# Reordered start-up and last pair: per-half mixing casts, product-major projections, and bank-by-bank projection, expert update and store at the end

A Trainium2 kernel in raw Bass, reviewed for correctness before it was run.

## The reference

~~~python
import numpy as np
import jax
import jax.numpy as jnp
def _softmax(x, axis=-1):
    return jax.nn.softmax(x, axis=axis)
def _gelu(x):
    return jax.nn.gelu(x, approximate=True)
def _silu(x):
    return jax.nn.silu(x)
def _sigmoid(x):
    return jax.nn.sigmoid(x)
def _layernorm(x, axis=-1, eps=1e-05):
    m = jnp.mean(x, axis=axis, keepdims=True)
    v = jnp.var(x, axis=axis, keepdims=True)
    return (x - m) / jnp.sqrt(v + eps)
def _scatter_add(tgt, idx, src, axis=0):
    return tgt.at[idx].add(src)
def _segment_sum(src, seg, n):
    return jax.ops.segment_sum(src, seg, n)
kernel_name = 'mk_adaln_ffn_d1_seqx_r4_e3015e'
def setup_inputs(seed: int=0):
    np.random.seed(seed)
    _w = jnp.asarray
    def _rec_inputs():
        import jax
        import jax.numpy as jnp
        _rk = jax.random.key(seed)
        x = -7.109e-05 + 0.9999 * jax.random.normal(jax.random.fold_in(_rk, 1), (64, 64, 1024), jnp.float32)
        _lenS = 64 - jax.random.randint(jax.random.fold_in(_rk, 7), (64,), 0, max(1, 64 // 4) + 1, jnp.int32)
        _lenS2 = 64 - jax.random.randint(jax.random.fold_in(_rk, 8), (64,), 0, max(1, 64 // 4) + 1, jnp.int32)
        itok_B_0_15 = jax.random.randint(jax.random.fold_in(_rk, 11), (64,), 0, 16, jnp.int32)
        return (x, itok_B_0_15)
    x, itok_B_0_15 = _rec_inputs()
    def _L0_cond_setup():
        import jax, jax.numpy as jnp
        import numpy as np
        NUM_CONDITIONS = 16
        IN_CH = 64
        OUT_CH = 64
        B = 64
        T = 1024
        key = jax.random.key(seed)
        k_x, k_w, k_c = jax.random.split(key, 3)
        x = jax.random.normal(k_x, (B, IN_CH, T), dtype=jnp.float32)
        bound = float(np.sqrt(6.0 / IN_CH))
        weights = jax.random.uniform(k_w, (NUM_CONDITIONS, IN_CH, OUT_CH), dtype=jnp.float32, minval=-bound, maxval=bound)
        condition = jax.random.randint(k_c, (B,), 0, NUM_CONDITIONS, dtype=jnp.int64)
        return {'x': x, 'weights': weights, 'condition': condition}
    _L0_cond_all = _L0_cond_setup()
    _L0_cond_in = {k: v for k, v in _L0_cond_all.items() if k in ('weights',)}
    del _L0_cond_all
    def _L0_ffn_setup():
        import jax, jax.numpy as jnp
        import numpy as np
        B, S, D_IN, D_OUT = (2, 512, 1024, 1024)
        E, K, R = (8, 2, 16)
        SCALING = 32.0 / 16.0
        key = jax.random.key(seed)
        ks = jax.random.split(key, 6)
        x = jax.random.normal(ks[0], (B, S, D_IN), dtype=jnp.float32)
        gate_w = jax.random.normal(ks[1], (E, D_IN), dtype=jnp.float32) * 0.02
        base_w = jax.random.normal(ks[2], (D_OUT, D_IN), dtype=jnp.float32) * 0.02
        base_b = jax.random.normal(ks[3], (D_OUT,), dtype=jnp.float32) * 0.02
        lora_A = jax.random.normal(ks[4], (E, R, D_IN), dtype=jnp.float32) * 0.02
        lora_B = jax.random.normal(ks[5], (E, D_OUT, R), dtype=jnp.float32) * 0.02
        return {'x': x, 'gate_w': gate_w, 'base_w': base_w, 'base_b': base_b, 'lora_A': lora_A, 'lora_B': lora_B}
    _L0_ffn_all = _L0_ffn_setup()
    _L0_ffn_in = {k: v for k, v in _L0_ffn_all.items() if k in ('gate_w', 'base_w', 'base_b', 'lora_A', 'lora_B')}
    del _L0_ffn_all
    return {'x': x, 'itok_B_0_15': itok_B_0_15, 'L0_cond_weights': _L0_cond_in['weights'], 'L0_ffn_gate_w': _L0_ffn_in['gate_w'], 'L0_ffn_base_w': _L0_ffn_in['base_w'], 'L0_ffn_base_b': _L0_ffn_in['base_b'], 'L0_ffn_lora_A': _L0_ffn_in['lora_A'], 'L0_ffn_lora_B': _L0_ffn_in['lora_B']}
def reference(x, itok_B_0_15, L0_cond_weights, L0_ffn_gate_w, L0_ffn_base_w, L0_ffn_base_b, L0_ffn_lora_A, L0_ffn_lora_B):
    import jax
    import jax.numpy as jnp
    def _L0_cond_ref(x, weights, condition):
        import jax, jax.numpy as jnp
        import numpy as np
        NUM_CONDITIONS = 16
        IN_CH = 64
        OUT_CH = 64
        B = 64
        T = 1024
        W = weights[condition]
        return jnp.einsum('bct,bcd->bdt', x, W)
    def _L0_ffn_ref(x, gate_w, base_w, base_b, lora_A, lora_B):
        import jax, jax.numpy as jnp
        import numpy as np
        B, S, D_IN, D_OUT = (2, 512, 1024, 1024)
        E, K, R = (8, 2, 16)
        SCALING = 32.0 / 16.0
        gate_logits = jnp.einsum('bsd,ed->bse', x, gate_w)
        weights, selected = jax.lax.top_k(gate_logits, K)
        weights = jax.nn.softmax(weights.astype(jnp.float32), axis=2).astype(x.dtype)
        result = jnp.einsum('bsd,od->bso', x, base_w) + base_b
        w_full = jnp.sum(jax.nn.one_hot(selected, E, dtype=x.dtype) * weights[..., None], axis=2)
        low = jnp.einsum('bsd,erd->ebsr', x, lora_A)
        lora_out = jnp.einsum('ebsr,eor,bse->bso', low, lora_B, w_full)
        result = result + SCALING * lora_out
        return result
    x = x + _L0_ffn_ref(_L0_cond_ref(x, L0_cond_weights, itok_B_0_15), L0_ffn_gate_w, L0_ffn_base_w, L0_ffn_base_b, L0_ffn_lora_A, L0_ffn_lora_B)
    return x
_drawn_inputs = setup_inputs
def setup_inputs(seed=0):
    import zlib
    import numpy as np
    out = dict(_drawn_inputs(seed))
    spreads = {}
    factors = {'L0_ffn_base_b': 4.057}
    for name, (base, spread) in spreads.items():
        noise = np.random.default_rng([zlib.crc32(name.encode()), seed]).standard_normal(out[name].shape)
        drawn = base * np.exp(spread * noise) if base else spread * noise
        out[name] = jnp.asarray(drawn.astype(out[name].dtype))
    for name, factor in factors.items():
        out[name] = (out[name] * factor).astype(out[name].dtype)
    return out
~~~

## The kernel before

This version passed the check below.

~~~python
from contextlib import ExitStack
import concourse.bass as bass
from concourse import mybir
ALU = mybir.AluOpType
ACT = mybir.ActivationFunctionType
F32 = mybir.dt.float32
F32R = mybir.dt.float32r
I32 = mybir.dt.int32
U32 = mybir.dt.uint32
AX_X = mybir.AxisListType.X
P = 128
TOP_K = 2
SCALING = 32.0 / 16.0
def adaln_ffn_kernel(
    nc: bass.Bass,
    x: bass.AP,
    condition: bass.AP,
    cond_w: bass.AP,
    proj_w: bass.AP,
    lora_b: bass.AP,
    base_b: bass.AP,
    out: bass.AP,
):
    B, CH, T = x.shape
    O = out.shape[2]
    ER = lora_b.shape[0]
    N = proj_w.shape[1]
    NE = N - O - ER
    RANK = ER // NE
    KT = T // P
    CONDITIONS = cond_w.shape[1] // CH
    PAIRS = B * CH // P
    HALF_K = KT // 2
    assert 2 * CH == P and ER == P and KT % 2 == 0 and PAIRS % 2 == 0 and O % 8 == 0
    BW = (N + 2) // 3 + (N + 2) // 3 % 2
    BANKS = [(0, BW), (BW, 2 * BW), (2 * BW, N)]
    TAIL = O - 2 * BW
    RANKS = (TAIL, TAIL + ER)
    GATES = (TAIL + ER, TAIL + ER + NE)
    STAGES = 4
    x_pairs = x.rearrange("(n two) c t -> n (two c) t", two=2)
    out_pairs = out.rearrange("(n two) c o -> n (two c) o", two=2)
    with ExitStack() as ctx:
        def sb(name, shape, dt):
            return ctx.enter_context(nc.sbuf_tensor(name, shape, dt))
        def sem(name):
            return ctx.enter_context(nc.semaphore(name))
        w_raw = sb("w_raw", [P, STAGES, N], F32)
        w_hi = sb("w_hi", [P, KT, N], F32R)
        w_lo = sb("w_lo", [P, KT, N], F32R)
        lb_raw = sb("lb_raw", [P, O], F32)
        lb_hi = sb("lb_hi", [P, O], F32R)
        lb_lo = sb("lb_lo", [P, O], F32R)
        bias = sb("bias", [P, O], F32)
        cw = sb("cw", [P, cond_w.shape[1]], F32)
        cond_sb = sb("cond_sb", [1, B], I32)
        ident = sb("ident", [P, P], F32)
        earlier = sb("earlier", [P, NE, NE], F32)
        x_sb = sb("x_sb", [P, 2, T], F32)
        w_pair = sb("w_pair", [P, 2, P], F32)
        y_hi = sb("y_hi", [P, 2, KT, P], F32R)
        y_lo = sb("y_lo", [P, 2, KT, P], F32R)
        res = sb("res", [P, 2, O], F32)
        logits_sb = sb("logits_sb", [P, NE], F32)
        top = sb("top", [P, 1], F32)
        below = sb("below", [P, NE], F32)
        exps = sb("exps", [P, NE], F32)
        greater = sb("greater", [P, NE, NE], F32)
        ties = sb("ties", [P, NE, NE], F32)
        rank = sb("rank", [P, NE], F32)
        chosen = sb("chosen", [P, NE], F32)
        sum_exps = sb("sum_exps", [P, 1], F32)
        scale = sb("scale", [P, 1], F32)
        gate = sb("gate", [P, NE], F32)
        low = sb("low", [P, ER], F32)
        lowT_hi = sb("lowT_hi", [P, P], F32R)
        lowT_lo = sb("lowT_lo", [P, P], F32R)
        acc = ctx.enter_context(nc.psum_tensor("acc", [P, 2, 3, 512], F32))
        mixed = ctx.enter_context(nc.psum_tensor("mixed", [P, 2, 512], F32))
        cond_in = sem("cond_in")
        cw_in = sem("cw_in")
        w_in = [sem(f"w_in{i}") for i in range(STAGES)]
        lb_in = sem("lb_in")
        bias_in = sem("bias_in")
        w_hi_ready = sem("w_hi_ready")
        w_ready = sem("w_ready")
        lb_hi_ready = sem("lb_hi_ready")
        lb_ready = sem("lb_ready")
        w_pair_zero = sem("w_pair_zero")
        ident_zero = sem("ident_zero")
        consts_ready = sem("consts_ready")
        x_in = [sem("x_in0"), sem("x_in1")]
        stored = [sem("stored0"), sem("stored1")]
        sel_ready = sem("sel_ready")
        mix_done = sem("mix_done")
        y_hi_ready = sem("y_hi_ready")
        y_ready = sem("y_ready")
        proj_done = sem("proj_done")
        logits_ready = sem("logits_ready")
        top_ready = sem("top_ready")
        below_ready = sem("below_ready")
        exp_ready = sem("exp_ready")
        compared = sem("compared")
        ties_ready = sem("ties_ready")
        ahead_ready = sem("ahead_ready")
        rank_ready = sem("rank_ready")
        chosen_ready = sem("chosen_ready")
        sum_exps_ready = sem("sum_exps_ready")
        scale_ready = sem("scale_ready")
        gate_ready = sem("gate_ready")
        low_ready = sem("low_ready")
        lowT_done = sem("lowT_done")
        lowT_hi_ready = sem("lowT_hi_ready")
        lowT_ready = sem("lowT_ready")
        lora_done = sem("lora_done")
        sum_ready = sem("sum_ready")
        res_ready = sem("res_ready")
        block = ctx.enter_context(nc.Block())
        LOOPS = (PAIRS - 4) // 2
        @block.sync
        def _(sp):
            sp.dma_start(cond_sb[:, :], condition).then_inc(cond_in, 16)
            for half in range(2):
                sp.dma_start(cw[half * CH:(half + 1) * CH, :], cond_w).then_inc(cw_in, 16)
            def load_x(j, c):
                sp.dma_start(x_sb[:, c % 2, :], x_pairs[2 * j + c]).then_inc(x_in[c % 2], 16)
            load_x(0, 0)
            for k in range(KT):
                if k >= STAGES:
                    sp.wait_ge(w_hi_ready, k - STAGES + 1)
                    sp.wait_ge(w_ready, k - STAGES + 1)
                sp.dma_start(w_raw[:, k % STAGES, :], proj_w[k * P:(k + 1) * P, :]).then_inc(w_in[k % STAGES], 16)
                if k == 0:
                    load_x(0, 1)
            sp.dma_start(bias[:, :], base_b.partition_broadcast(P)).then_inc(bias_in, 16)
            sp.dma_start(lb_raw[:, :], lora_b).then_inc(lb_in, 16)
            def step(j, c, first=False, last=False):
                s = 2 * j + c
                if not last:
                    mixed_halves = 2 * s + 2 if type(j) is int else sp.snap(2 * s + 2)
                    sp.wait_ge(sum_ready, s + 1)
                    sp.wait_ge(mix_done, mixed_halves)
                    load_x(j, c + 2)
                if not first:
                    store(j, c - 1)
            def store(j, c):
                sp.wait_ge(res_ready, 2 * j + c + 1)
                sp.dma_start(out_pairs[2 * j + c], res[:, c % 2, :]).then_inc(stored[c % 2], 16)
            step(0, 0, first=True)
            step(0, 1)
            with sp.Fori(0, LOOPS) as j:
                for u in (2, 3):
                    step(j, u)
            for s in (PAIRS - 2, PAIRS - 1):
                step(0, s, last=True)
            store(0, PAIRS - 1)
            for i in range(2):
                sp.wait_ge(stored[i], 16 * (PAIRS // 2))
        @block.gpsimd
        def _(pool):
            nc.gpsimd.memset(w_pair[:, :, :], 0.0).then_inc(w_pair_zero, 1)
            nc.gpsimd.memset(ident[:, :], 0.0).then_inc(ident_zero, 1)
            nc.gpsimd.memset(earlier[:, :, :], 0.0).then_inc(ident_zero, 1)
            pool.wait_ge(ident_zero, 2)
            for e in range(1, NE):
                nc.gpsimd.memset(earlier[:, e, 0:e], 1.0).then_inc(consts_ready, 1)
            nc.gpsimd.affine_select(out=ident[:, :], in_=ident[:, :], compare_op=ALU.not_equal, fill=1.0, base=0,
                                    pattern=[[-1, P]], channel_multiplier=1).then_inc(consts_ready, 1)
            def select(j, c):
                if c >= 2:
                    pool.wait_ge(mix_done, 2 * (2 * j + c) - 2)
                pool.wait_ge(sum_ready, 2 * j + c - 1) if c >= 2 else pool.wait_ge(consts_ready, NE)
                for b in range(2):
                    if b == 1 or c == 1:
                        pool.wait_ge(sel_ready, 2 * (2 * j + c) + b)
                    half = slice(b * CH, (b + 1) * CH)
                    cond = pool.value_load(cond_sb[0:1, bass.ds(4 * j + 2 * c + b, 1)], min_val=0,
                                           max_val=CONDITIONS - 1)
                    nc.gpsimd.tensor_copy(w_pair[half, c % 2, half], cw[half, bass.ds(cond * CH, CH)]) \
                        .then_inc(sel_ready, 1)
            def add_bias(j, c):
                if c >= 2:
                    pool.wait_ge(stored[c % 2], 16 * (j + c // 2))
                pool.wait_ge(x_in[c % 2], 16 * (j + c // 2 + 1))
                pool.wait_ge(sel_ready, 2 * min(PAIRS, 2 * j + c + 2) if type(j) is int else 2 * (2 * j + c + 2))
                nc.gpsimd.tensor_tensor(res[:, c % 2, :], x_sb[:, c % 2, :], bias[:, :], ALU.add).then_inc(sum_ready, 1)
            pool.wait_ge(cond_in, 16)
            pool.wait_ge(cw_in, 32)
            pool.wait_ge(w_pair_zero, 1)
            select(0, 0)
            select(0, 1)
            pool.wait_ge(bias_in, 16)
            add_bias(0, 0)
            select(0, 2)
            add_bias(0, 1)
            select(0, 3)
            with pool.Fori(0, LOOPS) as j:
                for u in (2, 3):
                    add_bias(j, u)
                    select(j, u + 2)
            add_bias(0, PAIRS - 2)
            add_bias(0, PAIRS - 1)
        @block.scalar
        def _(act):
            def y_high(j, c):
                if c >= 2:
                    act.wait_ge(proj_done, 2 * j + c - 1)
                for h in range(2):
                    act.wait_ge(mix_done, 2 * (2 * j + c) + h + 1)
                    nc.scalar.copy(y_hi[:, c % 2, h * HALF_K:(h + 1) * HALF_K, :],
                                   mixed[:, h, :].rearrange("p (k m) -> p k m", m=P)).then_inc(y_hi_ready, 1)
            def gate_exp(j, c):
                act.wait_ge(below_ready, 2 * j + c + 1)
                nc.scalar.activation(exps[:, :], below[:, :], ACT.Exp).then_inc(exp_ready, 1)
            def lowT_high(j, c):
                act.wait_ge(lowT_done, 2 * j + c + 1)
                if c >= 1:
                    act.wait_ge(lora_done, 2 * j + c)
                nc.scalar.copy(lowT_hi[:, :], mixed[:, 0, 0:P]).then_inc(lowT_hi_ready, 1)
            y_high(0, 0)
            for k in range(KT):
                act.wait_ge(w_in[k % STAGES], 16 * (k // STAGES + 1))
                nc.scalar.copy(w_hi[:, k, :], w_raw[:, k % STAGES, :]).then_inc(w_hi_ready, 1)
            act.wait_ge(lb_in, 16)
            nc.scalar.copy(lb_hi[:, :], lb_raw[:, :]).then_inc(lb_hi_ready, 1)
            def step(j, c, first=False, last=False):
                if not first:
                    gate_exp(j, c - 1)
                    lowT_high(j, c - 1)
                if not last:
                    y_high(j, c + 1)
            step(0, 0, first=True)
            step(0, 1)
            with act.Fori(0, LOOPS) as j:
                for u in (2, 3):
                    step(j, u)
            step(0, PAIRS - 2)
            step(0, PAIRS - 1, last=True)
            gate_exp(0, PAIRS - 1)
            lowT_high(0, PAIRS - 1)
        @block.vector
        def _(dve):
            def y_low(j, c):
                for h in range(2):
                    dve.wait_ge(y_hi_ready, 2 * (2 * j + c) + h + 1)
                    ks = slice(h * HALF_K, (h + 1) * HALF_K)
                    nc.vector.tensor_tensor(y_lo[:, c % 2, ks, :], mixed[:, h, :].rearrange("p (k m) -> p k m", m=P),
                                            y_hi[:, c % 2, ks, :].bitcast(F32), ALU.subtract).then_inc(y_ready, 1)
            def gating(j, c):
                n = 2 * j + c + 1
                logits = logits_sb[:, :]
                here = logits.unsqueeze(2).broadcast_to([P, NE, NE])
                other = logits.unsqueeze(1).broadcast_to([P, NE, NE])
                dve.wait_ge(proj_done, n)
                nc.vector.tensor_copy(logits_sb[:, :], acc[:, c % 2, 2, GATES[0]:GATES[1]]).then_inc(logits_ready, 1)
                dve.wait_ge(logits_ready, n)
                nc.vector.reduce_max(top[:, :], logits, AX_X).then_inc(top_ready, 1)
                nc.vector.tensor_tensor(ties[:, :, :], other, here, ALU.is_equal).then_inc(compared, 1)
                dve.wait_ge(top_ready, n)
                nc.vector.tensor_scalar(below[:, :], logits, top[:, :], None, ALU.subtract).then_inc(below_ready, 1)
                nc.vector.tensor_tensor(greater[:, :, :], other, here, ALU.is_gt).then_inc(compared, 1)
                dve.wait_ge(compared, 2 * n)
                nc.vector.tensor_tensor(ties[:, :, :], ties[:, :, :], earlier[:, :, :], ALU.mult) \
                    .then_inc(ties_ready, 1)
                dve.wait_ge(ties_ready, n)
                nc.vector.tensor_tensor(greater[:, :, :], greater[:, :, :], ties[:, :, :], ALU.add) \
                    .then_inc(ahead_ready, 1)
                dve.wait_ge(ahead_ready, n)
                nc.vector.reduce_sum(rank[:, :], greater[:, :, :], AX_X).then_inc(rank_ready, 1)
                dve.wait_ge(rank_ready, n)
                dve.wait_ge(exp_ready, n)
                nc.vector.scalar_tensor_tensor(out=chosen[:, :], in0=rank[:, :], scalar=float(TOP_K), in1=exps[:, :],
                                               op0=ALU.is_lt, op1=ALU.mult).then_inc(chosen_ready, 1)
                dve.wait_ge(chosen_ready, n)
                nc.vector.reduce_sum(sum_exps[:, :], chosen[:, :], AX_X).then_inc(sum_exps_ready, 1)
                dve.wait_ge(sum_exps_ready, n)
                nc.vector.reciprocal(scale[:, :], sum_exps[:, :]).then_inc(scale_ready, 1)
                dve.wait_ge(scale_ready, n)
                nc.vector.tensor_scalar(gate[:, :], chosen[:, :], scale[:, :], SCALING, ALU.mult, ALU.mult) \
                    .then_inc(gate_ready, 1)
                dve.wait_ge(gate_ready, n)
                if c >= 1:
                    dve.wait_ge(lowT_done, n - 1)
                nc.vector.tensor_tensor(low[:, :].rearrange("p (e r) -> p e r", r=RANK),
                                        acc[:, c % 2, 2, RANKS[0]:RANKS[1]].rearrange("p (e r) -> p e r", r=RANK),
                                        gate[:, :].unsqueeze(2).broadcast_to([P, NE, RANK]), ALU.mult) \
                    .then_inc(low_ready, 1)
            def lowT_low(j, c):
                n = 2 * j + c + 1
                dve.wait_ge(lowT_hi_ready, n)
                nc.vector.tensor_tensor(lowT_lo[:, :], mixed[:, 0, 0:P], lowT_hi[:, :].bitcast(F32), ALU.subtract) \
                    .then_inc(lowT_ready, 1)
            def finish(j, c):
                n = 2 * j + c + 1
                dve.wait_ge(lora_done, n)
                dve.wait_ge(sum_ready, n)
                wide = res[:, c % 2, 0:2 * BW].rearrange("p (b m) -> p b m", b=2)
                nc.vector.tensor_tensor(wide, acc[:, c % 2, 0:2, 0:BW], wide, ALU.add)
                tail = res[:, c % 2, 2 * BW:O]
                nc.vector.tensor_tensor(tail, acc[:, c % 2, 2, 0:TAIL], tail, ALU.add).then_inc(res_ready, 1)
            y_low(0, 0)
            for k in range(KT):
                dve.wait_ge(w_hi_ready, k + 1)
                nc.vector.tensor_tensor(w_lo[:, k, :], w_raw[:, k % STAGES, :], w_hi[:, k, :].bitcast(F32),
                                        ALU.subtract).then_inc(w_ready, 1)
            dve.wait_ge(lb_hi_ready, 1)
            nc.vector.tensor_tensor(lb_lo[:, :], lb_raw[:, :], lb_hi[:, :].bitcast(F32), ALU.subtract) \
                .then_inc(lb_ready, 1)
            dve.wait_ge(consts_ready, NE)
            def step(j, c, first=False, last=False):
                if not first:
                    gating(j, c - 1)
                    lowT_low(j, c - 1)
                if not last:
                    y_low(j, c + 1)
                if not first:
                    finish(j, c - 1)
            step(0, 0, first=True)
            step(0, 1)
            with dve.Fori(0, LOOPS) as j:
                for u in (2, 3):
                    step(j, u)
            step(0, PAIRS - 2)
            step(0, PAIRS - 1, last=True)
            gating(0, PAIRS - 1)
            lowT_low(0, PAIRS - 1)
            finish(0, PAIRS - 1)
        @block.tensor
        def _(pe):
            def project(c, k):
                for part, stationary in ((0, y_hi), (1, y_lo)):
                    for b, (lo, hi) in enumerate(BANKS):
                        for moving in (w_hi, w_lo)[:2 - part]:
                            last = nc.tensor.matmul(acc[:, c % 2, b, 0:hi - lo], stationary[:, c % 2, k, :],
                                                    moving[:, k, lo:hi],
                                                    start=(k == 0 and part == 0 and moving is w_hi),
                                                    stop=(k == KT - 1 and part == 1))
                return last
            def mix(j, c, h):
                pair = 2 * j + c
                if h == 0:
                    pe.wait_ge(x_in[c % 2], 16 * (j + c // 2 + 1))
                    pe.wait_ge(sel_ready, 2 * pair + 2)
                for k in range(HALF_K):
                    t = (h * HALF_K + k) * P
                    last = nc.tensor.matmul(mixed[:, h, k * P:(k + 1) * P], x_sb[:, c % 2, t:t + P],
                                            w_pair[:, c % 2, :], start=True, stop=True)
                last.then_inc(mix_done, 1)
            def transpose_low(j, c):
                pe.wait_ge(low_ready, 2 * j + c + 1)
                nc.tensor.transpose(mixed[:, 0, 0:P], low[:, :], ident[:, :]).then_inc(lowT_done, 1)
            def experts(j, c):
                pe.wait_ge(lowT_ready, 2 * j + c + 1)
                for part, stationary in ((0, lowT_hi), (1, lowT_lo)):
                    for b, (lo, hi) in enumerate(BANKS):
                        hi = min(hi, O)
                        for moving in (lb_hi, lb_lo)[:2 - part]:
                            last = nc.tensor.matmul(acc[:, c % 2, b, 0:hi - lo], stationary[:, :], moving[:, lo:hi],
                                                    start=False, stop=(part == 1), skip_group_check=True)
                last.then_inc(lora_done, 1)
            def step(j, c, first=False, last=False):
                s = 2 * j + c
                if c >= 2:
                    pe.wait_ge(res_ready, s - 1)
                for k in range(KT):
                    if k % HALF_K == 0:
                        pe.wait_ge(y_ready, 2 * s + k // HALF_K + 1)
                    if first:
                        pe.wait_ge(w_ready, k + 1)
                    done = project(c, k)
                    if k == KT - 1:
                        done.then_inc(proj_done, 1)
                    if k == 2 and not first:
                        transpose_low(j, c - 1)
                    if k == 3 and not last:
                        if not first:
                            pe.wait_ge(lowT_ready, s)
                        mix(j, c + 1, 0)
                    if k == 4 and not last:
                        mix(j, c + 1, 1)
                    if k == 5 and not first:
                        experts(j, c - 1)
            pe.wait_ge(consts_ready, NE)
            mix(0, 0, 0)
            mix(0, 0, 1)
            step(0, 0, first=True)
            pe.wait_ge(lb_ready, 1)
            step(0, 1)
            with pe.Fori(0, LOOPS) as j:
                for u in (2, 3):
                    step(j, u)
            step(0, PAIRS - 2)
            step(0, PAIRS - 1, last=True)
            transpose_low(0, PAIRS - 1)
            experts(0, PAIRS - 1)
def kernel(**inputs):
    import numpy as np
    import concourse.bacc as bacc
    from concourse.bass_utils import run_bass_kernel_spmd
    x = np.ascontiguousarray(inputs["x"])
    lora_a = np.asarray(inputs["L0_ffn_lora_A"])
    E, R, T = lora_a.shape
    base_w = np.asarray(inputs["L0_ffn_base_w"])
    cond_w = np.asarray(inputs["L0_cond_weights"])
    arrays = {
        "x": x,
        "condition": np.ascontiguousarray(inputs["itok_B_0_15"]).reshape(1, -1),
        "cond_w": np.ascontiguousarray(cond_w.transpose(1, 0, 2)).reshape(cond_w.shape[1], -1),
        "proj_w": np.ascontiguousarray(np.concatenate(
            [base_w, lora_a.reshape(E * R, T), np.asarray(inputs["L0_ffn_gate_w"])]).T),
        "lora_b": np.ascontiguousarray(np.asarray(inputs["L0_ffn_lora_B"]).transpose(0, 2, 1)).reshape(E * R, -1),
        "base_b": np.ascontiguousarray(inputs["L0_ffn_base_b"]),
    }
    nc = bacc.Bacc("TRN2", target_bir_lowering=False, num_devices=1)
    args = [nc.dram_tensor(f"in_{name}", a.shape, mybir.dt.from_np(a.dtype), kind="ExternalInput").ap()
            for name, a in arrays.items()]
    shape = (x.shape[0], x.shape[1], base_w.shape[0])
    out = nc.dram_tensor("out", shape, mybir.dt.float32, kind="ExternalOutput").ap()
    adaln_ffn_kernel(nc, *args, out)
    r = run_bass_kernel_spmd(nc, [{f"in_{name}": a for name, a in arrays.items()}], core_ids=[0])
    return r.results[0]["out"]
~~~

## The change

The change shortens the two ends of the pipeline. At the start, the casts of the first mixed pair are interleaved with the weight splits, and the first projection begins on the high parts as soon as they exist, taking the low parts when they arrive. At the end, the last pair is projected bank by bank with the gate and rank bank first. Its gating then overlaps the projection of bank 0, and the result is added and stored in pieces as the banks complete.

~~~diff
--- before.py
+++ after.py
@@ -129,9 +129,9 @@
                 if k >= STAGES:
                     sp.wait_ge(w_hi_ready, k - STAGES + 1)
                     sp.wait_ge(w_ready, k - STAGES + 1)
                 sp.dma_start(w_raw[:, k % STAGES, :], proj_w[k * P:(k + 1) * P, :]).then_inc(w_in[k % STAGES], 16)
-                if k == 0:
+                if k == 2:
                     load_x(0, 1)
             sp.dma_start(bias[:, :], base_b.partition_broadcast(P)).then_inc(bias_in, 16)
             sp.dma_start(lb_raw[:, :], lora_b).then_inc(lb_in, 16)
             def step(j, c, first=False, last=False):
@@ -152,11 +152,16 @@
                 for u in (2, 3):
                     step(j, u)
             for s in (PAIRS - 2, PAIRS - 1):
                 step(0, s, last=True)
-            store(0, PAIRS - 1)
-            for i in range(2):
-                sp.wait_ge(stored[i], 16 * (PAIRS // 2))
+            last = PAIRS - 1
+            sp.wait_ge(res_ready, PAIRS)
+            sp.dma_start(out_pairs[last, :, 0:BW], res[:, last % 2, 0:BW]).then_inc(stored[last % 2], 16)
+            sp.dma_start(out_pairs[last, :, 2 * BW:O], res[:, last % 2, 2 * BW:O]).then_inc(stored[last % 2], 16)
+            sp.wait_ge(res_ready, PAIRS + 1)
+            sp.dma_start(out_pairs[last, :, BW:2 * BW], res[:, last % 2, BW:2 * BW]).then_inc(stored[last % 2], 16)
+            sp.wait_ge(stored[0], 16 * (PAIRS // 2))
+            sp.wait_ge(stored[1], 16 * (PAIRS // 2 + 2))
         @block.gpsimd
         def _(pool):
             nc.gpsimd.memset(w_pair[:, :, :], 0.0).then_inc(w_pair_zero, 1)
             nc.gpsimd.memset(ident[:, :], 0.0).then_inc(ident_zero, 1)
@@ -201,25 +206,27 @@
             add_bias(0, PAIRS - 2)
             add_bias(0, PAIRS - 1)
         @block.scalar
         def _(act):
-            def y_high(j, c):
+            def y_high(j, c, h):
                 if c >= 2:
                     act.wait_ge(proj_done, 2 * j + c - 1)
-                for h in range(2):
-                    act.wait_ge(mix_done, 2 * (2 * j + c) + h + 1)
-                    nc.scalar.copy(y_hi[:, c % 2, h * HALF_K:(h + 1) * HALF_K, :],
-                                   mixed[:, h, :].rearrange("p (k m) -> p k m", m=P)).then_inc(y_hi_ready, 1)
+                act.wait_ge(mix_done, 2 * (2 * j + c) + h + 1)
+                nc.scalar.copy(y_hi[:, c % 2, h * HALF_K:(h + 1) * HALF_K, :],
+                               mixed[:, h, :].rearrange("p (k m) -> p k m", m=P)).then_inc(y_hi_ready, 1)
             def gate_exp(j, c):
                 act.wait_ge(below_ready, 2 * j + c + 1)
                 nc.scalar.activation(exps[:, :], below[:, :], ACT.Exp).then_inc(exp_ready, 1)
             def lowT_high(j, c):
                 act.wait_ge(lowT_done, 2 * j + c + 1)
                 if c >= 1:
                     act.wait_ge(lora_done, 2 * j + c)
                 nc.scalar.copy(lowT_hi[:, :], mixed[:, 0, 0:P]).then_inc(lowT_hi_ready, 1)
-            y_high(0, 0)
             for k in range(KT):
+                if k == 0:
+                    y_high(0, 0, 0)
+                if k == 1:
+                    y_high(0, 0, 1)
                 act.wait_ge(w_in[k % STAGES], 16 * (k // STAGES + 1))
                 nc.scalar.copy(w_hi[:, k, :], w_raw[:, k % STAGES, :]).then_inc(w_hi_ready, 1)
             act.wait_ge(lb_in, 16)
             nc.scalar.copy(lb_hi[:, :], lb_raw[:, :]).then_inc(lb_hi_ready, 1)
@@ -227,9 +234,10 @@
                 if not first:
                     gate_exp(j, c - 1)
                     lowT_high(j, c - 1)
                 if not last:
-                    y_high(j, c + 1)
+                    y_high(j, c + 1, 0)
+                    y_high(j, c + 1, 1)
             step(0, 0, first=True)
             step(0, 1)
             with act.Fori(0, LOOPS) as j:
                 for u in (2, 3):
@@ -239,14 +247,13 @@
             gate_exp(0, PAIRS - 1)
             lowT_high(0, PAIRS - 1)
         @block.vector
         def _(dve):
-            def y_low(j, c):
-                for h in range(2):
-                    dve.wait_ge(y_hi_ready, 2 * (2 * j + c) + h + 1)
-                    ks = slice(h * HALF_K, (h + 1) * HALF_K)
-                    nc.vector.tensor_tensor(y_lo[:, c % 2, ks, :], mixed[:, h, :].rearrange("p (k m) -> p k m", m=P),
-                                            y_hi[:, c % 2, ks, :].bitcast(F32), ALU.subtract).then_inc(y_ready, 1)
+            def y_low(j, c, h):
+                dve.wait_ge(y_hi_ready, 2 * (2 * j + c) + h + 1)
+                ks = slice(h * HALF_K, (h + 1) * HALF_K)
+                nc.vector.tensor_tensor(y_lo[:, c % 2, ks, :], mixed[:, h, :].rearrange("p (k m) -> p k m", m=P),
+                                        y_hi[:, c % 2, ks, :].bitcast(F32), ALU.subtract).then_inc(y_ready, 1)
             def gating(j, c):
                 n = 2 * j + c + 1
                 logits = logits_sb[:, :]
                 here = logits.unsqueeze(2).broadcast_to([P, NE, NE])
@@ -293,14 +300,22 @@
             def finish(j, c):
                 n = 2 * j + c + 1
                 dve.wait_ge(lora_done, n)
                 dve.wait_ge(sum_ready, n)
-                wide = res[:, c % 2, 0:2 * BW].rearrange("p (b m) -> p b m", b=2)
-                nc.vector.tensor_tensor(wide, acc[:, c % 2, 0:2, 0:BW], wide, ALU.add)
-                tail = res[:, c % 2, 2 * BW:O]
-                nc.vector.tensor_tensor(tail, acc[:, c % 2, 2, 0:TAIL], tail, ALU.add).then_inc(res_ready, 1)
-            y_low(0, 0)
+                add_bank(c, slice(0, 2))
+                add_bank(c, 2).then_inc(res_ready, 1)
+            def add_bank(c, b):
+                if type(b) is slice:
+                    part = res[:, c % 2, 0:2 * BW].rearrange("p (b m) -> p b m", b=2)
+                    return nc.vector.tensor_tensor(part, acc[:, c % 2, b, 0:BW], part, ALU.add)
+                lo, hi = BANKS[b][0], min(BANKS[b][1], O)
+                part = res[:, c % 2, lo:hi]
+                return nc.vector.tensor_tensor(part, acc[:, c % 2, b, 0:hi - lo], part, ALU.add)
             for k in range(KT):
+                if k == 0:
+                    y_low(0, 0, 0)
+                if k == 1:
+                    y_low(0, 0, 1)
                 dve.wait_ge(w_hi_ready, k + 1)
                 nc.vector.tensor_tensor(w_lo[:, k, :], w_raw[:, k % STAGES, :], w_hi[:, k, :].bitcast(F32),
                                         ALU.subtract).then_inc(w_ready, 1)
             dve.wait_ge(lb_hi_ready, 1)
@@ -311,9 +326,10 @@
                 if not first:
                     gating(j, c - 1)
                     lowT_low(j, c - 1)
                 if not last:
-                    y_low(j, c + 1)
+                    y_low(j, c + 1, 0)
+                    y_low(j, c + 1, 1)
                 if not first:
                     finish(j, c - 1)
             step(0, 0, first=True)
             step(0, 1)
@@ -323,20 +339,22 @@
             step(0, PAIRS - 2)
             step(0, PAIRS - 1, last=True)
             gating(0, PAIRS - 1)
             lowT_low(0, PAIRS - 1)
-            finish(0, PAIRS - 1)
+            dve.wait_ge(lora_done, PAIRS)
+            dve.wait_ge(sum_ready, PAIRS)
+            add_bank(PAIRS - 1, 2)
+            add_bank(PAIRS - 1, 0).then_inc(res_ready, 1)
+            dve.wait_ge(lora_done, PAIRS + 1)
+            add_bank(PAIRS - 1, 1).then_inc(res_ready, 1)
         @block.tensor
         def _(pe):
-            def project(c, k):
-                for part, stationary in ((0, y_hi), (1, y_lo)):
-                    for b, (lo, hi) in enumerate(BANKS):
-                        for moving in (w_hi, w_lo)[:2 - part]:
-                            last = nc.tensor.matmul(acc[:, c % 2, b, 0:hi - lo], stationary[:, c % 2, k, :],
-                                                    moving[:, k, lo:hi],
-                                                    start=(k == 0 and part == 0 and moving is w_hi),
-                                                    stop=(k == KT - 1 and part == 1))
-                return last
+            PRODUCTS = [(y_hi, w_hi), (y_hi, w_lo), (y_lo, w_hi)]
+            def project(c, k, b, product):
+                y_part, w_part = PRODUCTS[product]
+                lo, hi = BANKS[b]
+                return nc.tensor.matmul(acc[:, c % 2, b, 0:hi - lo], y_part[:, c % 2, k, :], w_part[:, k, lo:hi],
+                                        start=(k == 0 and product == 0), stop=(k == KT - 1 and product == 2))
             def mix(j, c, h):
                 pair = 2 * j + c
                 if h == 0:
                     pe.wait_ge(x_in[c % 2], 16 * (j + c // 2 + 1))
@@ -348,52 +366,88 @@
                 last.then_inc(mix_done, 1)
             def transpose_low(j, c):
                 pe.wait_ge(low_ready, 2 * j + c + 1)
                 nc.tensor.transpose(mixed[:, 0, 0:P], low[:, :], ident[:, :]).then_inc(lowT_done, 1)
-            def experts(j, c):
-                pe.wait_ge(lowT_ready, 2 * j + c + 1)
-                for part, stationary in ((0, lowT_hi), (1, lowT_lo)):
-                    for b, (lo, hi) in enumerate(BANKS):
-                        hi = min(hi, O)
-                        for moving in (lb_hi, lb_lo)[:2 - part]:
-                            last = nc.tensor.matmul(acc[:, c % 2, b, 0:hi - lo], stationary[:, :], moving[:, lo:hi],
-                                                    start=False, stop=(part == 1), skip_group_check=True)
-                last.then_inc(lora_done, 1)
-            def step(j, c, first=False, last=False):
+            def experts(c, b):
+                lo, hi = BANKS[b][0], min(BANKS[b][1], O)
+                for low_part, lb_part in ((lowT_hi, lb_hi), (lowT_hi, lb_lo), (lowT_lo, lb_hi)):
+                    last = nc.tensor.matmul(acc[:, c % 2, b, 0:hi - lo], low_part[:, :], lb_part[:, lo:hi],
+                                            start=False, stop=(low_part is lowT_lo), skip_group_check=True)
+                return last
+            def first_step():
+                for k in range(KT):
+                    if k % HALF_K == 0:
+                        pe.wait_ge(y_hi_ready, k // HALF_K + 1)
+                    pe.wait_ge(w_hi_ready, k + 1)
+                    for b in range(3):
+                        project(0, k, b, 0)
+                    pe.wait_ge(w_ready, k + 1)
+                    for b in range(3):
+                        project(0, k, b, 1)
+                    if k % HALF_K == 0:
+                        pe.wait_ge(y_ready, k // HALF_K + 1)
+                    for b in range(3):
+                        done = project(0, k, b, 2)
+                    if k == 4:
+                        mix(0, 1, 0)
+                    if k == 5:
+                        mix(0, 1, 1)
+                done.then_inc(proj_done, 1)
+            def step(j, c):
                 s = 2 * j + c
                 if c >= 2:
                     pe.wait_ge(res_ready, s - 1)
                 for k in range(KT):
                     if k % HALF_K == 0:
                         pe.wait_ge(y_ready, 2 * s + k // HALF_K + 1)
-                    if first:
-                        pe.wait_ge(w_ready, k + 1)
-                    done = project(c, k)
-                    if k == KT - 1:
+                    for product in range(3):
+                        for b in range(3):
+                            done = project(c, k, b, product)
+                    if k == 2:
+                        transpose_low(j, c - 1)
+                    if k == 3:
+                        pe.wait_ge(lowT_ready, s)
+                        mix(j, c + 1, 0)
+                    if k == 4:
+                        mix(j, c + 1, 1)
+                    if k == 5:
+                        for b in range(3):
+                            last = experts(c - 1, b)
+                        last.then_inc(lora_done, 1)
+                done.then_inc(proj_done, 1)
+            def last_step(c):
+                pe.wait_ge(res_ready, c - 1)
+                pe.wait_ge(y_ready, 2 * c + 2)
+                for b in (2, 0, 1):
+                    for k in range(KT):
+                        for product in range(3):
+                            done = project(c, k, b, product)
+                        if b == 2 and k == 5:
+                            transpose_low(0, c - 1)
+                    if b == 2:
                         done.then_inc(proj_done, 1)
-                    if k == 2 and not first:
-                        transpose_low(j, c - 1)
-                    if k == 3 and not last:
-                        if not first:
-                            pe.wait_ge(lowT_ready, s)
-                        mix(j, c + 1, 0)
-                    if k == 4 and not last:
-                        mix(j, c + 1, 1)
-                    if k == 5 and not first:
-                        experts(j, c - 1)
+                        pe.wait_ge(lowT_ready, c)
+                        for before in range(3):
+                            last = experts(c - 1, before)
+                        last.then_inc(lora_done, 1)
+                    if b == 0:
+                        transpose_low(0, c)
+                        pe.wait_ge(lowT_ready, c + 1)
+                        experts(c, 2)
+                        experts(c, 0).then_inc(lora_done, 1)
+                    if b == 1:
+                        experts(c, 1).then_inc(lora_done, 1)
             pe.wait_ge(consts_ready, NE)
             mix(0, 0, 0)
             mix(0, 0, 1)
-            step(0, 0, first=True)
+            first_step()
             pe.wait_ge(lb_ready, 1)
             step(0, 1)
             with pe.Fori(0, LOOPS) as j:
                 for u in (2, 3):
                     step(j, u)
             step(0, PAIRS - 2)
-            step(0, PAIRS - 1, last=True)
-            transpose_low(0, PAIRS - 1)
-            experts(0, PAIRS - 1)
+            last_step(PAIRS - 1)
 def kernel(**inputs):
     import numpy as np
     import concourse.bacc as bacc
     from concourse.bass_utils import run_bass_kernel_spmd
~~~

## The check

The check is the build for the chip, then a run in the instruction-level simulator with its race detector on. The run must end, and the outputs must be finite and agree with the reference within bounds. The ways it can end:

A. it passes
B. a data race: two accesses to the same memory (SBUF, PSUM or DRAM) that nothing orders, a PSUM bank conflict among them
C. a semaphore race: a wait that different increments can meet, or an increment or clear that is not ordered with a wait and can change what the wait sees
D. deadlock or hang: instructions wait on each other for ever, whether the build finds the cycle, the simulator stops, or the run times out
E. NaN or inf turns up in an output or on the way
F. wrong values: finite, but they differ from the reference by more than the check allows
G. a read of memory that was never written or still holds another tile's data, or an access out of bounds
H. the build refuses the kernel: no space, an operand or instruction that the hardware rules do not allow, or a check of the builder such as low-precision accumulation
I. the chip stops the program with an error

## The review, before the run

Sizes: N=1160, BW=388, banks (0,388), (388,776), (776,1160), TAIL=248, ranks 248..376, gates 376..384, PAIRS=32, LOOPS=14. The loops cover pairs 2..29.

**Tail counts (least trusted).**
- `lora_done`: pairs 0..29 give 30, `experts(30)` in `last_step` gives 31, `experts(c, 0)` gives 32 and `experts(c, 1)` gives 33. DVE waits 31 in `finish(30)`, then 32 (`PAIRS`), then 33. ACT's `lowT_high(31)` waits 31, so `lowT_hi` is not overwritten before `experts(30)` has read it.
- `res_ready`: `finish` gives 31 over pairs 0..30, then bank 0 gives 32 and bank 1 gives 33. SP waits 31, 32 and 33. The bank 2 add carries no increment but precedes bank 0 on DVE. The earlier version relied on the same in-order rule for its wide add.
- `stored[1]`: 15 odd stores plus 3 pieces is 18, matching `16 * (PAIRS // 2 + 2)`. The final wait needs every increment, so sharing the semaphore is unambiguous. Pool's last wait on it (240) is ordered before the three pieces through `sum_ready`, DVE and `res_ready`. `stored[0]` gets 16 stores.

**Tail progress.** PE waits `res_ready` 30 and `y_ready` 64; both come from DVE step 30. `transpose_low(0, 30)` needs `low_ready` 31, which needs `proj_done` 31 from `step(0, 30)`. `proj_done` 32 follows bank 2 alone, which holds every column `gating(31)` reads. `low_ready` 32 needs `finish(30)`, hence `lora_done` 31, issued before PE starts bank 0. No cycle.

**Tail PSUM.**
- `gating(31)` reads `acc[:,1,2]` while PE writes `acc[:,1,0]`.
- `experts(c, 2)` waits `lowT_ready` 32, so those reads are finished.
- The bank 2 and bank 0 adds overlap PE only in bank 1, and bank 1 is read after 33. The Trainium skill's PSUM page makes same-bank, same-quadrant overlap an error; none occurs.
- `mixed[:, 0]` is rewritten by `transpose_low(0, 31)` only after `lowT_ready` 31, which covers both readers.
- `acc` slot 1 is reused after `finish(29)`.

**First step.**
- The `y_hi` reads follow `y_hi_ready` 1 and 2, `w_hi` follows `w_hi_ready` k+1, `w_lo` follows `w_ready` k+1, and `y_lo` follows `y_ready`.
- `mix(0, 1, 0)` comes after k=4's wait for `y_ready` 2, so both halves of `mixed` have been consumed.
- `load_x(0, 1)` at k=2 precedes SP's first stage wait at k=4, so `x_in[1]` is reachable.
- ACT and DVE interleave the halves at the same k, and both need only the two mixes that PE issues first.

**Steady state.** The `lowT_ready` wait at k=3 serves both the mix and the later experts with the same value s. `y_high` repeats its `proj_done` wait per half, which is harmless. Reuse of `y_hi` and `y_lo` stays gated on the projection of pair s-1.

**Accumulation flags.** `start` is true at k=0, product 0, once per bank, and always first there. The same page says a starting matmul clears bits across the whole 2 KiB bank, so a second start in a bank of `acc` within one pair would lose partial sums. `stop` falls on k=7, product 2. Experts use `start=False` on banks whose bits are set.

**Numerics.** Each bank still receives hi·hi, hi·lo, lo·hi per k in the old order, and likewise in the experts. Sums and expert selection should therefore be unchanged.

**Shapes.** `add_bank` with a slice reproduces the wide add, and bank 2 is clipped to 776..1024. The three pieces tile 0..1024 in `res` and DRAM without overlap. Their DRAM rows interleave with stride 1024, so a detector using only bounding ranges could object, though no byte is shared. `add_bank` is defined before `finish` is first called.

A 0.91, B 0.03, C 0.02, D 0.01, E 0.005, F 0.01, G 0.005, H 0.005, I 0.005.

Forecast: A

## The result

The version passed the check.

## An earlier try

An earlier version of this change failed with a data race:

~~~text
PsumBankConflict: PSUM bank conflict (core 0): Activation READ(mixed) and the earlier PE WRITE(mixed) both use PSUM bank 6, partitions 0-31, and nothing orders them: the earlier instruction is PE instruction #9 and engine Activation is only synchronized with PE instructions through #8. Two engines may not access one 2048-byte PSUM bank within the same 32-partition quadrant at the same time, reads included and whether or not their bytes overlap (here partitions 0-127 on PE and 0-127 on Activation): the bank is one single-ported RAM per partition and the hardware does not arbitrate. On trn2 the NEFF runs to completion and NRT reports TRAINIUM_NC_ERROR_TYPE_PSUM_COLLISION (NRT_EXEC_COMPLETED_WITH_ERR, code 1004), a colliding read can return corrupted data and a colliding Activation or DVE write is mostly dropped; measured for every pairing of a PE write, an Activation read or write and a DVE read or write in one block, clean across quadrants and across banks. Order the two with a semaphore wait, or put them on different banks. (neuron-cc's scheduler fences such pairs, in a pass concourse does not run; Tile serializes the accesses to each PSUM bank.)
[cut]
~~~

From that version to this one:

~~~diff
--- before.py
+++ after.py
@@ -130,7 +130,7 @@
                     sp.wait_ge(w_hi_ready, k - STAGES + 1)
                     sp.wait_ge(w_ready, k - STAGES + 1)
                 sp.dma_start(w_raw[:, k % STAGES, :], proj_w[k * P:(k + 1) * P, :]).then_inc(w_in[k % STAGES], 16)
-                if k == 0:
+                if k == 2:
                     load_x(0, 1)
             sp.dma_start(bias[:, :], base_b.partition_broadcast(P)).then_inc(bias_in, 16)
             sp.dma_start(lb_raw[:, :], lora_b).then_inc(lb_in, 16)
@@ -153,9 +153,14 @@
                     step(j, u)
             for s in (PAIRS - 2, PAIRS - 1):
                 step(0, s, last=True)
-            store(0, PAIRS - 1)
-            for i in range(2):
-                sp.wait_ge(stored[i], 16 * (PAIRS // 2))
+            last = PAIRS - 1
+            sp.wait_ge(res_ready, PAIRS)
+            sp.dma_start(out_pairs[last, :, 0:BW], res[:, last % 2, 0:BW]).then_inc(stored[last % 2], 16)
+            sp.dma_start(out_pairs[last, :, 2 * BW:O], res[:, last % 2, 2 * BW:O]).then_inc(stored[last % 2], 16)
+            sp.wait_ge(res_ready, PAIRS + 1)
+            sp.dma_start(out_pairs[last, :, BW:2 * BW], res[:, last % 2, BW:2 * BW]).then_inc(stored[last % 2], 16)
+            sp.wait_ge(stored[0], 16 * (PAIRS // 2))
+            sp.wait_ge(stored[1], 16 * (PAIRS // 2 + 2))
         @block.gpsimd
         def _(pool):
             nc.gpsimd.memset(w_pair[:, :, :], 0.0).then_inc(w_pair_zero, 1)
@@ -202,13 +207,12 @@
             add_bias(0, PAIRS - 1)
         @block.scalar
         def _(act):
-            def y_high(j, c):
+            def y_high(j, c, h):
                 if c >= 2:
                     act.wait_ge(proj_done, 2 * j + c - 1)
-                for h in range(2):
-                    act.wait_ge(mix_done, 2 * (2 * j + c) + h + 1)
-                    nc.scalar.copy(y_hi[:, c % 2, h * HALF_K:(h + 1) * HALF_K, :],
-                                   mixed[:, h, :].rearrange("p (k m) -> p k m", m=P)).then_inc(y_hi_ready, 1)
+                act.wait_ge(mix_done, 2 * (2 * j + c) + h + 1)
+                nc.scalar.copy(y_hi[:, c % 2, h * HALF_K:(h + 1) * HALF_K, :],
+                               mixed[:, h, :].rearrange("p (k m) -> p k m", m=P)).then_inc(y_hi_ready, 1)
             def gate_exp(j, c):
                 act.wait_ge(below_ready, 2 * j + c + 1)
                 nc.scalar.activation(exps[:, :], below[:, :], ACT.Exp).then_inc(exp_ready, 1)
@@ -217,8 +221,11 @@
                 if c >= 1:
                     act.wait_ge(lora_done, 2 * j + c)
                 nc.scalar.copy(lowT_hi[:, :], mixed[:, 0, 0:P]).then_inc(lowT_hi_ready, 1)
-            y_high(0, 0)
             for k in range(KT):
+                if k == 0:
+                    y_high(0, 0, 0)
+                if k == 1:
+                    y_high(0, 0, 1)
                 act.wait_ge(w_in[k % STAGES], 16 * (k // STAGES + 1))
                 nc.scalar.copy(w_hi[:, k, :], w_raw[:, k % STAGES, :]).then_inc(w_hi_ready, 1)
             act.wait_ge(lb_in, 16)
@@ -228,7 +235,8 @@
                     gate_exp(j, c - 1)
                     lowT_high(j, c - 1)
                 if not last:
-                    y_high(j, c + 1)
+                    y_high(j, c + 1, 0)
+                    y_high(j, c + 1, 1)
             step(0, 0, first=True)
             step(0, 1)
             with act.Fori(0, LOOPS) as j:
@@ -240,12 +248,11 @@
             lowT_high(0, PAIRS - 1)
         @block.vector
         def _(dve):
-            def y_low(j, c):
-                for h in range(2):
-                    dve.wait_ge(y_hi_ready, 2 * (2 * j + c) + h + 1)
-                    ks = slice(h * HALF_K, (h + 1) * HALF_K)
-                    nc.vector.tensor_tensor(y_lo[:, c % 2, ks, :], mixed[:, h, :].rearrange("p (k m) -> p k m", m=P),
-                                            y_hi[:, c % 2, ks, :].bitcast(F32), ALU.subtract).then_inc(y_ready, 1)
+            def y_low(j, c, h):
+                dve.wait_ge(y_hi_ready, 2 * (2 * j + c) + h + 1)
+                ks = slice(h * HALF_K, (h + 1) * HALF_K)
+                nc.vector.tensor_tensor(y_lo[:, c % 2, ks, :], mixed[:, h, :].rearrange("p (k m) -> p k m", m=P),
+                                        y_hi[:, c % 2, ks, :].bitcast(F32), ALU.subtract).then_inc(y_ready, 1)
             def gating(j, c):
                 n = 2 * j + c + 1
                 logits = logits_sb[:, :]
@@ -294,12 +301,20 @@
                 n = 2 * j + c + 1
                 dve.wait_ge(lora_done, n)
                 dve.wait_ge(sum_ready, n)
-                wide = res[:, c % 2, 0:2 * BW].rearrange("p (b m) -> p b m", b=2)
-                nc.vector.tensor_tensor(wide, acc[:, c % 2, 0:2, 0:BW], wide, ALU.add)
-                tail = res[:, c % 2, 2 * BW:O]
-                nc.vector.tensor_tensor(tail, acc[:, c % 2, 2, 0:TAIL], tail, ALU.add).then_inc(res_ready, 1)
-            y_low(0, 0)
+                add_bank(c, slice(0, 2))
+                add_bank(c, 2).then_inc(res_ready, 1)
+            def add_bank(c, b):
+                if type(b) is slice:
+                    part = res[:, c % 2, 0:2 * BW].rearrange("p (b m) -> p b m", b=2)
+                    return nc.vector.tensor_tensor(part, acc[:, c % 2, b, 0:BW], part, ALU.add)
+                lo, hi = BANKS[b][0], min(BANKS[b][1], O)
+                part = res[:, c % 2, lo:hi]
+                return nc.vector.tensor_tensor(part, acc[:, c % 2, b, 0:hi - lo], part, ALU.add)
             for k in range(KT):
+                if k == 0:
+                    y_low(0, 0, 0)
+                if k == 1:
+                    y_low(0, 0, 1)
                 dve.wait_ge(w_hi_ready, k + 1)
                 nc.vector.tensor_tensor(w_lo[:, k, :], w_raw[:, k % STAGES, :], w_hi[:, k, :].bitcast(F32),
                                         ALU.subtract).then_inc(w_ready, 1)
@@ -312,7 +327,8 @@
                     gating(j, c - 1)
                     lowT_low(j, c - 1)
                 if not last:
-                    y_low(j, c + 1)
+                    y_low(j, c + 1, 0)
+                    y_low(j, c + 1, 1)
                 if not first:
                     finish(j, c - 1)
             step(0, 0, first=True)
@@ -324,18 +340,20 @@
             step(0, PAIRS - 1, last=True)
             gating(0, PAIRS - 1)
             lowT_low(0, PAIRS - 1)
-            finish(0, PAIRS - 1)
+            dve.wait_ge(lora_done, PAIRS)
+            dve.wait_ge(sum_ready, PAIRS)
+            add_bank(PAIRS - 1, 2)
+            add_bank(PAIRS - 1, 0).then_inc(res_ready, 1)
+            dve.wait_ge(lora_done, PAIRS + 1)
+            add_bank(PAIRS - 1, 1).then_inc(res_ready, 1)
         @block.tensor
         def _(pe):
-            def project(c, k):
-                for part, stationary in ((0, y_hi), (1, y_lo)):
-                    for b, (lo, hi) in enumerate(BANKS):
-                        for moving in (w_hi, w_lo)[:2 - part]:
-                            last = nc.tensor.matmul(acc[:, c % 2, b, 0:hi - lo], stationary[:, c % 2, k, :],
-                                                    moving[:, k, lo:hi],
-                                                    start=(k == 0 and part == 0 and moving is w_hi),
-                                                    stop=(k == KT - 1 and part == 1))
-                return last
+            PRODUCTS = [(y_hi, w_hi), (y_hi, w_lo), (y_lo, w_hi)]
+            def project(c, k, b, product):
+                y_part, w_part = PRODUCTS[product]
+                lo, hi = BANKS[b]
+                return nc.tensor.matmul(acc[:, c % 2, b, 0:hi - lo], y_part[:, c % 2, k, :], w_part[:, k, lo:hi],
+                                        start=(k == 0 and product == 0), stop=(k == KT - 1 and product == 2))
             def mix(j, c, h):
                 pair = 2 * j + c
                 if h == 0:
@@ -343,58 +361,92 @@
                     pe.wait_ge(sel_ready, 2 * pair + 2)
                 for k in range(HALF_K):
                     t = (h * HALF_K + k) * P
-                    for b in range(2):
-                        half = slice(b * CH, (b + 1) * CH)
-                        last = nc.tensor.matmul(mixed[:, b, h*256+k * CH:h*256+(k + 1) * CH], x_sb[half, c % 2, t:t + P],
-                                            w_pair[half, c % 2, half], start=True, stop=True)
+                    last = nc.tensor.matmul(mixed[:, h, k * P:(k + 1) * P], x_sb[:, c % 2, t:t + P],
+                                            w_pair[:, c % 2, :], start=True, stop=True)
                 last.then_inc(mix_done, 1)
             def transpose_low(j, c):
                 pe.wait_ge(low_ready, 2 * j + c + 1)
                 nc.tensor.transpose(mixed[:, 0, 0:P], low[:, :], ident[:, :]).then_inc(lowT_done, 1)
-            def experts(j, c):
-                pe.wait_ge(lowT_ready, 2 * j + c + 1)
-                for part, stationary in ((0, lowT_hi), (1, lowT_lo)):
-                    for b, (lo, hi) in enumerate(BANKS):
-                        hi = min(hi, O)
-                        for moving in (lb_hi, lb_lo)[:2 - part]:
-                            last = nc.tensor.matmul(acc[:, c % 2, b, 0:hi - lo], stationary[:, :], moving[:, lo:hi],
-                                                    start=False, stop=(part == 1), skip_group_check=True)
-                last.then_inc(lora_done, 1)
-            def step(j, c, first=False, last=False):
+            def experts(c, b):
+                lo, hi = BANKS[b][0], min(BANKS[b][1], O)
+                for low_part, lb_part in ((lowT_hi, lb_hi), (lowT_hi, lb_lo), (lowT_lo, lb_hi)):
+                    last = nc.tensor.matmul(acc[:, c % 2, b, 0:hi - lo], low_part[:, :], lb_part[:, lo:hi],
+                                            start=False, stop=(low_part is lowT_lo), skip_group_check=True)
+                return last
+            def first_step():
+                for k in range(KT):
+                    if k % HALF_K == 0:
+                        pe.wait_ge(y_hi_ready, k // HALF_K + 1)
+                    pe.wait_ge(w_hi_ready, k + 1)
+                    for b in range(3):
+                        project(0, k, b, 0)
+                    pe.wait_ge(w_ready, k + 1)
+                    for b in range(3):
+                        project(0, k, b, 1)
+                    if k % HALF_K == 0:
+                        pe.wait_ge(y_ready, k // HALF_K + 1)
+                    for b in range(3):
+                        done = project(0, k, b, 2)
+                    if k == 4:
+                        mix(0, 1, 0)
+                    if k == 5:
+                        mix(0, 1, 1)
+                done.then_inc(proj_done, 1)
+            def step(j, c):
                 s = 2 * j + c
                 if c >= 2:
                     pe.wait_ge(res_ready, s - 1)
                 for k in range(KT):
                     if k % HALF_K == 0:
                         pe.wait_ge(y_ready, 2 * s + k // HALF_K + 1)
-                    if first:
-                        pe.wait_ge(w_ready, k + 1)
-                    done = project(c, k)
-                    if k == KT - 1:
+                    for product in range(3):
+                        for b in range(3):
+                            done = project(c, k, b, product)
+                    if k == 2:
+                        transpose_low(j, c - 1)
+                    if k == 3:
+                        pe.wait_ge(lowT_ready, s)
+                        mix(j, c + 1, 0)
+                    if k == 4:
+                        mix(j, c + 1, 1)
+                    if k == 5:
+                        for b in range(3):
+                            last = experts(c - 1, b)
+                        last.then_inc(lora_done, 1)
+                done.then_inc(proj_done, 1)
+            def last_step(c):
+                pe.wait_ge(res_ready, c - 1)
+                pe.wait_ge(y_ready, 2 * c + 2)
+                for b in (2, 0, 1):
+                    for k in range(KT):
+                        for product in range(3):
+                            done = project(c, k, b, product)
+                        if b == 2 and k == 5:
+                            transpose_low(0, c - 1)
+                    if b == 2:
                         done.then_inc(proj_done, 1)
-                    if k == 2 and not first:
-                        transpose_low(j, c - 1)
-                    if k == 3 and not last:
-                        if not first:
-                            pe.wait_ge(lowT_ready, s)
-                        mix(j, c + 1, 0)
-                    if k == 4 and not last:
-                        mix(j, c + 1, 1)
-                    if k == 5 and not first:
-                        experts(j, c - 1)
+                        pe.wait_ge(lowT_ready, c)
+                        for before in range(3):
+                            last = experts(c - 1, before)
+                        last.then_inc(lora_done, 1)
+                    if b == 0:
+                        transpose_low(0, c)
+                        pe.wait_ge(lowT_ready, c + 1)
+                        experts(c, 2)
+                        experts(c, 0).then_inc(lora_done, 1)
+                    if b == 1:
+                        experts(c, 1).then_inc(lora_done, 1)
             pe.wait_ge(consts_ready, NE)
             mix(0, 0, 0)
             mix(0, 0, 1)
-            step(0, 0, first=True)
+            first_step()
             pe.wait_ge(lb_ready, 1)
             step(0, 1)
             with pe.Fori(0, LOOPS) as j:
                 for u in (2, 3):
                     step(j, u)
             step(0, PAIRS - 2)
-            step(0, PAIRS - 1, last=True)
-            transpose_low(0, PAIRS - 1)
-            experts(0, PAIRS - 1)
+            last_step(PAIRS - 1)
 def kernel(**inputs):
     import numpy as np
     import concourse.bacc as bacc
~~~

## Which parts matter

Each of these was run through the same check:

- the change without its part at lines 133 to 158 (from `if k == 0:`) of the kernel before: failed with a data race ("RaceCondition: Single-core race (core 0) / WRITE(res) without proper synchronization with prior op READ(res) that updates stored1 to 256, but this WRITE only waited on stored1 >= 240. The prior op is SDMA packets on HWDGE queue of SP (qSPDynamicHW) engines 0,1,2,3,4,5,6,7,8,9,10,11,12,13,14,15 (#76 on engine 0). / Prior Instruction I-141 :  SP DMACopy wait:S[res_ready]>=32 out=[dt.float32@out_set+4063232:[[1024, 128], [1, 1024]]] in=[dt.float32@res_set+1024:[[2048, 128], [1, 1024]]] queue=qSPDynamicHW mode=Copy oob_is_err=True cce_op=AluOpType.bypass sin")

## Why

The version passes. Two failing runs show what one of its orderings and its bank mapping of `mixed` are worth. The rest is counted from the code, and the pass agrees with it.

**Last store against last add.** DVE finishes pair 31 in the order bank 2, bank 0, bank 1. `add_bank(PAIRS - 1, 0).then_inc(res_ready, 1)` brings `res_ready` to 32, and `add_bank(PAIRS - 1, 1).then_inc(res_ready, 1)` to 33. SP sends columns 0..388 and 776..1024 after 32, and columns 388..776 only after `sp.wait_ge(res_ready, PAIRS + 1)`.

The run without the part at lines 133 to 158 keeps the single full-width store. Its message shows that store waiting `S[res_ready]>=32` while reading 1024 columns from `res_set+1024`. The output offset 4063232 is 31 × 131072, which is pair 31. The write to `res` that races with it had "only waited on stored1 >= 240", which is the value Pool's last `add_bias` waits for. By the code, the add still to come after 32 is bank 1. The move of `load_x(0, 1)` lies in the same part, and this run does not test it separately.

**One bank per half of the mix.** ACT reads half 0 after `mix_done` 1 while PE goes on to half 1. This is safe because `mix` writes only `mixed[:, h, k * P:(k + 1) * P]`. `acc` fills six banks, so `mixed` takes banks 6 and 7, one per half.

The earlier try wrote `mixed[:, b, h*256+k * CH:h*256+(k + 1) * CH]`, so each half touched both banks. Its other removed lines match the kernel before, so the failure belongs to this mapping. Half 0 had 4 × 2 = 8 matmuls. If the tool numbers matmuls from 1, #9 opens half 1 in bank 6. That fits "only synchronized with PE instructions through #8". This try says nothing about the new start or tail.

**PSUM in the last step.** Bank 2 of slot 1 is complete when `proj_done` reaches 32, and it holds the ranks and gates that `gating(31)` reads. PE returns to that bank only after `pe.wait_ge(lowT_ready, c + 1)`. DVE's reads of the bank are already covered by the `low_ready` 32 wait in `transpose_low(0, 31)` just before it; returning before both could overlap them (not run). `proj_done` 32 no longer means that `y_hi` and `y_lo` are free. That is harmless because no later pair overwrites them.

DVE waits `lora_done` 32 before adding banks 2 and 0, and 33 before bank 1. Waiting only for 32 before bank 1 would read a bank PE may still be writing (not run).

**`mixed` bank 0.** `pe.wait_ge(y_ready, 2 * c + 2)` is 64, so `transpose_low(0, 30)` follows the reads of pair 31's mix. `pe.wait_ge(lowT_ready, c)` is 31, so `transpose_low(0, 31)` follows both readers of pair 30's transpose.

**First step.** Each product follows the wait for its own operands: `y_hi_ready`, `w_hi_ready`, `w_ready`, `y_ready`. `mix(0, 1, 0)` follows k=4's wait for `y_ready` 2, so both banks of `mixed` have been read by then.

**Counts and sums.** `stored[1]` receives 15 + 3 increments of 16, equal to `16 * (PAIRS // 2 + 2)`. Within a bank the products keep the old order for each k, and `start` is set once per bank, on its first matmul.

**Not settled.** No run isolates the first step, the ACT and DVE interleave or the product order. No timing is shown.

## On a chip

SP stores columns 776..1024 of the last pair on an increment carried by the next DVE add, since `add_bank(PAIRS - 1, 2)` has none of its own. The Trainium skill's VectorE page calls the gap between two Vector instructions no data-visibility fence, so the pass leaves open whether that increment always covers the earlier add's writes on silicon. Nothing shown is a run on a chip.

## The review in hindsight

The forecast was right. The deciding step was counting the tail semaphores with real numbers: `lora_done` to 33, `res_ready` to 33, `stored[1]` to 18 increments of 16. Each was then set against its waiter. The left-out run later showed the `res_ready` part to be load-bearing, since a full store at 32 races with the last add.

The per-bank PSUM walk was also the right method, and the earlier try failed on a bank conflict of that kind. The review did not spell out that each half of `mix` stays in its own bank of `mixed`. This change leaves `mix` alone, so nothing was lost. It also did not name the `y_ready` 64 wait as one that protects bank 0 of `mixed` from `transpose_low(0, 30)`. That wait is in the code, and the gap is a small one.

## What to carry to other kernels

When the last step of a pipeline is split into pieces, recount every semaphore the pieces now increment, and check that each consumer touches only the pieces its count covers. A wait value that meant "all done" before the split can mean "part done" after it, and a store left at the old value can race. When a reader starts after half of a PSUM result, check that the other half is written to a different bank, because disjoint columns of one bank still conflict within the same 32-partition quadrant.
